# A change to a kernel

A Trainium2 kernel in Tile for eight cores. Each change is traced through the code before it is run; then its result is given, and at the end why.

## The inputs

From the reference program:

~~~python
kernel_name = 'mk_cond_seq_d2_seqx_r2_c563f6'
~~~

The reference program's inputs, by name, type and shape, before any split over the cores:

~~~text
x: bfloat16 [8, 512, 512]
cond_2048: bfloat16 [8, 1024]
mask_BxSx1_fk1: bfloat16 [8, 512, 1]
mask_BxS_ff1: bfloat16 [8, 512]
L0_cond_ln_w: bfloat16 [512]
L0_cond_ln_b: bfloat16 [512]
L0_cond_Wq: bfloat16 [512, 512]
L0_cond_bq: bfloat16 [512]
L0_cond_Wk: bfloat16 [512, 512]
L0_cond_bk: bfloat16 [512]
L0_cond_Wv: bfloat16 [512, 512]
L0_cond_bv: bfloat16 [512]
L0_cond_W_emb: bfloat16 [1024, 1024]
L0_cond_b_emb: bfloat16 [1024]
L0_cond_ln2_w: bfloat16 [512]
L0_cond_ln2_b: bfloat16 [512]
L0_cond_W_out: bfloat16 [512, 512]
L0_cond_b_out: bfloat16 [512]
L1_cond_norm_w: bfloat16 [512]
L1_cond_norm_b: bfloat16 [512]
L1_cond_q_w: bfloat16 [512, 512]
L1_cond_q_b: bfloat16 [512]
L1_cond_k_w: bfloat16 [512, 512]
L1_cond_k_b: bfloat16 [512]
L1_cond_v_w: bfloat16 [512, 512]
L1_cond_v_b: bfloat16 [512]
L1_cond_emb_w: bfloat16 [1024, 1024]
L1_cond_emb_b: bfloat16 [1024]
L1_cond_sb_norm_w: bfloat16 [512]
L1_cond_sb_norm_b: bfloat16 [512]
L1_cond_out_w: bfloat16 [512, 512]
L1_cond_out_b: bfloat16 [512]
~~~

## The kernel

This version passes the check below. Parts that the changes do not touch are left out, as marked.

~~~python
from concourse import bass, mybir
from concourse.libnrt import PhysicalAddress, get_dma_mask_from_physical, logical_to_physical_core_id
BF = mybir.dt.bfloat16
F32 = mybir.dt.float32
ALU = mybir.AluOpType
ACTF = mybir.ActivationFunctionType
AX = mybir.AxisListType
P = 128
T = 512
D = 512
NT = 4
EPS = 1e-5
def input_shard_spec():
    b = ("core_a", "core_b", "hbm")
    return {
        "x": (b, None, None),
        "cond_2048": (b, None),
        "mask_BxSx1_fk1": (b, None, None),
        "mask_BxS_ff1": (b, None),
    }
SAFE_LO, SAFE_HI = 1e-30, 1e30
SAFE_SCORE2 = 3600.0
def kernel(tc, ins, outs):
    nc = tc.nc
    out = outs[0]
    V, S, G, PE = nc.vector, nc.scalar, nc.gpsimd, nc.tensor
    branch_engines = [mybir.EngineType.PE, mybir.EngineType.DVE, mybir.EngineType.Activation]
    import contextlib
    with contextlib.ExitStack() as ctx:
        cst = ctx.enter_context(tc.sbuf_pool(name="cst", bufs=1))
# ... lines 31 to 36 left out
        def bank(dt=F32):
            if dt == F32:
                return psB.tile([P, 512], F32, name="bk", tag="bk")
            return psB.tile([P, 1024], BF, name="bkh", tag="bk")
        x_sb = act.tile([P, NT, D], BF, name="x_sb")
# ... lines 42 to 58 left out
        rowsA = cst.tile([16, P], BF, name="rowsA")
        rowsB = cst.tile([64, P], BF, name="rowsB")
        NA = load_rows(rowsA, ["L0_cond_ln_w", "L0_cond_ln_b", "mask_BxSx1_fk1", "L0_cond_bq"], nc.scalar, 0)
        def load_w(name, eng, pieces=2, tag=None):
            w = wp.tile([P, 4, D], BF, name="w_" + name, tag=tag or name)
            src = ins[name].rearrange("(c p) d -> p c d", p=P)
            step = 4 // pieces
            for i in range(pieces):
                eng.dma_start(out=w[:, i * step:(i + 1) * step, :], in_=src[:, i * step:(i + 1) * step, :])
            return w
        def load_bc(ap, name, eng):
            t_ = cst.tile([P, D], BF, name=name)
            eng.dma_start(out=t_[:], in_=ap.to_broadcast([P, D]))
            return t_
# ... lines 73 to 80 left out
        NB = load_rows(rowsB, ["mask_BxS_ff1", "cond_2048", "L0_cond_ln2_w", "L0_cond_ln2_b", "L0_cond_b_emb",
                               "L1_cond_norm_w", "L1_cond_norm_b", "L1_cond_q_b", "L1_cond_k_b",
                               "L1_cond_sb_norm_w", "L1_cond_sb_norm_b", "L1_cond_emb_b"], nc.sync, NA)
        def load_emb(name, eng):
            w = wp.tile([P, 8, 2 * D], BF, name="we_" + name)
            src = ins[name].rearrange("(c p) d -> p c d", p=P)
            for i in range(4):
                eng.dma_start(out=w[:, 2 * i:2 * i + 2, :], in_=src[:, 2 * i:2 * i + 2, :])
            return w
        we0 = load_emb("L0_cond_W_emb", nc.sync)
        wo0 = load_w("L0_cond_W_out", nc.sync, 1)
        bq0r = cst.tile([1, D], BF, name="bq0r")
# ... lines 93 to 97 left out
        we1 = load_emb("L1_cond_emb_w", nc.sync)
# ... lines 99 to 103 left out
        warm = cst.tile([P, D], BF, name="warm")
        V.memset(warm[:], 0.0)
        mhalf = cst.tile([P, NT], F32, name="mhalf")
        V.memset(mhalf[:], -0.5)
        ones1 = cst.tile([1, P], BF, name="ones1")
        V.memset(ones1[:], 1.0)
        onesc = cst.tile([P, 1], BF, name="onesc")
        V.memset(onesc[:], 1.0)
        mean = cst.tile([P, P], BF, name="mean")
        V.memset(mean[:], 1.0 / P)
        tiny = cst.tile([P, 1], F32, name="tiny")
        S.activation(out=tiny[:], in_=mhalf[:, 0:1], func=ACTF.Exp)
        ident = cst.tile([P, P], BF, name="ident")
# ... lines 117 to 119 left out
        pair = cst.tile([P, 2], BF, name="pair")
# ... lines 121 to 123 left out
        heads = cst.tile([P, 4], BF, name="heads")
# ... lines 125 to 127 left out
        att_bd = cst.tile([P, 4, P], BF, name="att_bd")
        V.memset(att_bd[:], 0.0)
        def keep_busy(n):
            wps = bank()
            for i in range(n):
                PE.matmul(wps[:], lhsT=warm[:, :P], rhs=warm[:], start=True, stop=True)
        keep_busy(13)
        colA = cst.tile([P, NA], F32, name="colA")
        colB = cst.tile([P, NB], F32, name="colB")
        def columns(rows, n, col):
            colp = bank(BF)
            PE.transpose(colp[:, :n], rows[:n, :], ident[:n, :n])
            S.activation(out=col[:], in_=colp[:, :n], func=ACTF.Copy)
        def cvs(name):
            a, r = where[name]
            return colA[:, a:a + r] if a < NA else colB[:, a - NA:a - NA + r]
        def cv(name, c):
            return cvs(name)[:, c:c + 1]
        class Norm:
            def __init__(self, src, z, tag, zsrc=None, chunks=1):
                self.src, self.z, self.tag, self.chunks = src, z, tag, chunks
                self.zsrc = src if zsrc is None else zsrc
                self.st = rot.tile([P, chunks, 6], F32, name="stt", tag="stt" + tag)
                join(self)
            def moments(self):
                for k in range(self.chunks):
                    self.chunk(k)
            def chunk(self, k):
                w = D // self.chunks
                V.bn_stats(out=self.st[:, k, :], in_=self.src[:, k * w:(k + 1) * w])
            def gathered(self):
                V.bn_aggr(out=self.mv, in_=self.st[:])
            def apply(self):
                V.tensor_scalar(out=self.z, in0=self.zsrc, scalar1=self.mv[:, 0:1], scalar2=self.rs, op0=ALU.subtract, op1=ALU.mult)
        def join(*norms):
            n, tag = len(norms), norms[0].tag
            mv = rot.tile([P, n, 2], F32, name="mv", tag="mv%d" % n + tag)
            rs = rot.tile([P, n], F32, name="rs", tag="rs%d" % n + tag)
            for i, n_ in enumerate(norms):
                n_.all_mv, n_.all_rs = mv, rs
                n_.mv, n_.rs = mv[:, i, :], rs[:, i:i + 1]
        def rstd(norm):
            V.tensor_scalar(out=norm.all_rs[:], in0=norm.all_mv[:, :, 1], scalar1=EPS, scalar2=None, op0=ALU.add)
            G.tensor_tensor(out=norm.all_rs[:], in0=norm.all_rs[:], in1=mhalf[:, :norm.all_rs.shape[1]], op=ALU.pow)
        def stats(*norms):
            join(*norms)
            for f in (Norm.moments, Norm.gathered):
                for n_ in norms:
                    f(n_)
            rstd(norms[0])
        def turned(z, tiles):
            wd = P * len(tiles)
            tps = [bank(BF), bank(BF)]
            for i, t in enumerate(tiles):
                for c in range(4):
                    o = (c % 2) * wd + i * P
                    PE.transpose(tps[c // 2][:, o:o + P], z[:, t, c * P:(c + 1) * P], ident[:])
            return tps
        def transposed(z, w, b, dst, tiles, only_dve=False):
            wd = P * len(tiles)
            n0 = tiles[0] * P
            tps = turned(z, tiles)
            for c in (0, 2, 1, 3):
                src = tps[c // 2][:, (c % 2) * wd:(c % 2 + 1) * wd]
                d = dst[:, c, n0:n0 + wd]
                if c < 2 or only_dve:
                    V.tensor_scalar(out=d, in0=src, scalar1=w(c), scalar2=b(c), op0=ALU.mult, op1=ALU.add)
                else:
                    S.activation(out=d, in_=src, func=ACTF.Identity, scale=w(c), bias=b(c))
        def mask_weight(mbc, name, tag):
            mm = cst.tile([P, 1], F32, name="mm" + tag)
            V.tensor_reduce(out=mm[:], in_=mbc[:], axis=AX.X, op=ALU.max)
            em = cst.tile([P, NT], F32, name="em" + tag)
            V.tensor_scalar(out=em[:], in0=cvs(name), scalar1=mm[:], scalar2=1e6, op0=ALU.subtract, op1=ALU.mult)
            emb = cst.tile([P, NT], BF, name="embb" + tag)
            S.activation(out=emb[:], in_=em[:], func=ACTF.Exp)
            emv = cst.tile([P, NT], F32, name="emv" + tag)
            V.tensor_tensor(out=emv[:], in0=emb[:], in1=cvs(name), op=ALU.mult)
            return mm, emb, emv
        def value_bias(bv, emv, tag):
            bvm = act.tile([P, NT, D], BF, name="bvm" + tag, tag="bvm" + tag)
            for t in range(NT):
                G.tensor_tensor(out=bvm[:, t, :], in0=bv[:], in1=emv[:, t:t + 1].to_broadcast([P, D]), op=ALU.mult)
            return bvm
        def all_true(good, n, total, tag):
            rows = good.shape[0]
            fp = bank()
            PE.matmul(fp[0:1, :n], lhsT=onesc[:rows, :], rhs=good, start=True, stop=True)
            cnt = cst.tile([1, 1], F32, name="cnt" + tag)
            V.tensor_reduce(out=cnt[:], in_=fp[0:1, :n], axis=AX.X, op=ALU.add)
            flag = cst.tile([1, 1], mybir.dt.int32, name="flag" + tag)
            V.tensor_scalar(out=flag[:], in0=cnt[:], scalar1=total - 0.5, scalar2=None, op0=ALU.is_lt)
            return flag
        def unsafe(flag, label, engines=branch_engines):
            return tc.If(nc.values_load(flag[0:1, 0:1], engines=engines, min_val=0, max_val=1), label=label, preferred_fallthrough_block=False)
        def with_bias(src, bo, tag):
            xb = act.tile([P, NT - 1, D], BF, name="xb" + tag, tag="xb")
            for t in range(NT - 1):
                G.tensor_tensor(out=xb[:, t, :], in0=src[:, t, :], in1=bo[:], op=ALU.add)
            return xb
        z0 = act.tile([P, NT, D], BF, name="z0", tag="z")
        xnT = act.tile([P, 4, T], BF, name="xnT", tag="xnT")
        ek = act.tile([P, NT, D], BF, name="ek", tag="e1")
        vv = act.tile([P, NT, D], BF, name="vv", tag="e3")
        eqT = act.tile([P, 4, T], BF, name="eqT", tag="e2")
        sums = cst.tile([P, 36], F32, name="sums")
        rec = cst.tile([P, 36], F32, name="rec")
        y0 = act.tile([P, NT, D], BF, name="y0", tag="e4")
        lnw, lnb = (lambda c: cv("L0_cond_ln_w", c)), (lambda c: cv("L0_cond_ln_b", c))
        def key(t):
            kp = bank()
            for c in range(4):
                PE.matmul(kp[:], lhsT=xnT[:, c, t * P:(t + 1) * P], rhs=wk0[:, c, :], start=(c == 0), stop=(c == 3))
            S.activation(out=ek[:, t, :], in_=kp[:], func=ACTF.Exp)
        def query(j):
            qp = bank()
            for c in range(4):
                PE.matmul(qp[:], lhsT=wq0[:, c, j * P:(j + 1) * P], rhs=xnT[:, c, :], start=(c == 0), stop=(c == 3))
            S.activation(out=eqT[:, j, :], in_=qp[:], func=ACTF.Exp, bias=cv("L0_cond_bq", j))
        def value0(t):
            vp = bank()
            for c in range(4):
                PE.matmul(vp[:], lhsT=xnT[:, c, t * P:(t + 1) * P], rhs=wv0[:, c, :], start=(c == 0), stop=(c == 3))
            V.scalar_tensor_tensor(out=vv[:, t, :], in0=vp[:], scalar=emv0[:, t:t + 1], in1=bvm0[:, t, :], op0=ALU.mult, op1=ALU.add)
        n0 = [Norm(x_sb[:, t, :], z0[:, t, :], "a%d" % t) for t in range(NT)]
        join(n0[0], n0[1])
# ... lines 254 to 284 left out
        V.tensor_copy(out=sums[:, 0:4], in_=sp[:, 0:4])
        V.reciprocal(out=rec[:, 0:4], in_=sums[:, 0:4])
# ... lines 287 to 292 left out
        sig = cst.tile([P, 8], F32, name="sig")
        S.activation(out=sig[:], in_=cvs("cond_2048"), func=ACTF.Tanh, scale=0.5)
        V.tensor_scalar(out=sig[:], in0=sig[:], scalar1=1.0, scalar2=0.5, op0=ALU.add, op1=ALU.mult)
        silb = cst.tile([P, 8], BF, name="silb")
        V.tensor_tensor(out=silb[:], in0=sig[:], in1=cvs("cond_2048"), op=ALU.mult)
        query(1)
        def mix_k():
            ap_ = bank()
            for j in range(4):
                for t in range(NT):
                    PE.matmul(ap_[:, j * P:(j + 1) * P], lhsT=ek[:, t, j * P:(j + 1) * P], rhs=vv[:, t, j * P:(j + 1) * P],
                              start=(t == 0), stop=(t == 3))
            ap3 = ap_[:].rearrange("p (j l) -> p j l", j=4)
            for hh in range(2):
                sl = slice(64 * hh, 64 * hh + 64)
                V.tensor_tensor(out=att_bd[sl, :, sl], in0=ap3[sl, :, sl],
                                in1=rec[sl, 0:4].unsqueeze(2).to_broadcast([64, 4, 64]), op=ALU.mult)
        def mixed(t):
            yp = bank()
            for j in range(4):
                PE.matmul(yp[:, j * P:(j + 1) * P], lhsT=eqT[:, j, t * P:(t + 1) * P], rhs=att_bd[:, j, :], start=True, stop=True)
            V.tensor_tensor(out=y0[:, t, :].rearrange("p (h d) -> p h d", h=8), in0=yp[:].rearrange("p (h d) -> p h d", h=8),
                            in1=rec[:, 4 + 8 * t:12 + 8 * t].unsqueeze(2).to_broadcast([P, 8, 64]), op=ALU.mult)
        mix_k()
        query(2)
        query(3)
        va = act.tile([P, NT, 16, 33], BF, name="va")
# ... lines 320 to 323 left out
        for j in range(4):
            for t in range(NT):
                o = t * 8 + 2 * j
                PE.matmul(sq_[:, o:o + 2], lhsT=eqT[:, j, t * P:(t + 1) * P], rhs=pair[:], start=True, stop=True)
        V.tensor_copy(out=sums[:, 4:36], in_=sq_[:, 0:32])
        good = cst.tile([P, 36], BF, name="good")
        low = cst.tile([P, 36], BF, name="low")
        V.reciprocal(out=rec[:, 4:36], in_=sums[:, 4:36])
        V.tensor_scalar(out=low[:], in0=sums[:], scalar1=SAFE_LO, scalar2=None, op0=ALU.is_gt)
        V.scalar_tensor_tensor(out=good[:], in0=sums[:], scalar=SAFE_HI, in1=low[:], op0=ALU.is_lt, op1=ALU.mult)
        mixed(0)
        flag0 = all_true(good[:], 36, 36.0 * P, "0")
        mixed(1)
        def condition(we, be, tag):
            ep = bank()
            for j in range(8):
                for c in range(8):
                    PE.matmul(ep[:, j:j + 1], lhsT=we[:, c, j * P:(j + 1) * P], rhs=silb[:, c:c + 1], start=(c == 0), stop=(c == 7))
            e = cst.tile([P, 8], F32, name="e" + tag)
            V.tensor_tensor(out=e[:], in0=ep[:, :8], in1=cvs(be), op=ALU.add)
            return e
        def style_begin(out, t, res, bo, cols):
            PE.matmul(out, lhsT=mean[:], rhs=bo[:, cols], start=True, stop=False)
            PE.matmul(out, lhsT=ident[:], rhs=res[:, t, cols], start=False, stop=False)
        opa = psA.tile([P, 1024], F32, name="opa", tag="st")
        opb = psA.tile([P, 1024], F32, name="opb", tag="st")
        halves = [slice(0, 512), slice(512, 1024)]
        op0 = [(opa, opb)[t // 2][:, halves[t % 2]] for t in range(NT)]
        for t in range(NT):
            style_begin(op0[t], t, x_sb, bo0, slice(0, D))
        with unsafe(flag0, "l0"):
            mb = fbk.tile([1, T], F32, name="mb", tag="f_s")
            V.tensor_scalar(out=mb[:], in0=m0bc[0:1, :], scalar1=mm0[0:1, :], scalar2=1e6, op0=ALU.subtract, op1=ALU.mult)
            mbhi = fbk.tile([1, T], BF, name="mbhi", tag="f_p")
            V.tensor_copy(out=mbhi[:], in_=mb[:])
            mblo = fbk.tile([1, T], BF, name="mblo", tag="f_lo")
            V.tensor_tensor(out=mblo[:], in0=mb[:], in1=mbhi[:], op=ALU.subtract)
            fmax = fbk.tile([P, 8], F32, name="fmax", tag="f_max")
            for j in range(4):
# ... lines 363 to 365 left out
                PE.matmul(kp[:], lhsT=ones1[:], rhs=mbhi[:], start=False, stop=False)
                PE.matmul(kp[:], lhsT=ones1[:], rhs=mblo[:], start=False, stop=True)
                V.tensor_reduce(out=fmax[:, j:j + 1], in_=kp[:], axis=AX.X, op=ALU.max, negate=True)
                fe = fbk.tile([P, T], BF, name="fe", tag="f_e")
                S.activation(out=fe[:], in_=kp[:], func=ACTF.Exp, bias=fmax[:, j:j + 1], accum_out=sums[:, j:j + 1])
                tp = bank(BF)
                for t in range(NT):
                    PE.transpose(tp[:, t * P:(t + 1) * P], fe[:, t * P:(t + 1) * P], ident[:])
                V.tensor_copy(out=ek[:, :, j * P:(j + 1) * P], in_=tp[:, :512].rearrange("p (t d) -> p t d", t=4))
            for t in range(NT):
                qp = bank()
                for c in range(4):
                    PE.matmul(qp[:], lhsT=xnT[:, c, t * P:(t + 1) * P], rhs=wq0[:, c, :], start=(c == 0), stop=False)
                PE.matmul(qp[:], lhsT=ones1[:], rhs=bq0r[:], start=False, stop=True)
                q3 = qp[:].rearrange("p (h d) -> p h d", h=8)
                fm = fbk.tile([P, 8], F32, name="fm", tag="f_max")
                V.tensor_reduce(out=fm[:], in_=q3, axis=AX.X, op=ALU.max)
                fq = fbk.tile([P, D], F32, name="fq", tag="f_q")
                V.tensor_tensor(out=fq[:].rearrange("p (h d) -> p h d", h=8), in0=q3,
                                in1=fm[:].unsqueeze(2).to_broadcast([P, 8, 64]), op=ALU.subtract)
                fe = fbk.tile([P, D], BF, name="feq", tag="f_e")
                S.activation(out=fe[:], in_=fq[:], func=ACTF.Exp)
                V.tensor_reduce(out=sums[:, 4 + 8 * t:12 + 8 * t], in_=fe[:].rearrange("p (h d) -> p h d", h=8), axis=AX.X, op=ALU.add)
                tp = bank(BF)
                for j in range(4):
                    PE.transpose(tp[:, j * P:(j + 1) * P], fe[:, j * P:(j + 1) * P], ident[:])
                V.tensor_copy(out=eqT[:, :, t * P:(t + 1) * P], in_=tp[:, :512].rearrange("p (j n) -> p j n", j=4))
                vp = bank()
                for c in range(4):
                    PE.matmul(vp[:], lhsT=xnT[:, c, t * P:(t + 1) * P], rhs=wv0[:, c, :], start=(c == 0), stop=(c == 3))
                V.tensor_tensor(out=vv[:, t, :], in0=vp[:], in1=bv0[:], op=ALU.add)
                V.tensor_scalar(out=vv[:, t, :], in0=vv[:, t, :], scalar1=cv("mask_BxSx1_fk1", t), scalar2=None, op0=ALU.mult)
            V.reciprocal(out=rec[:], in_=sums[:])
            mix_k()
            mixed(0)
            mixed(1)
        def conditioned(e, lw, lb, tag):
            A = cst.tile([P, 4], F32, name="A" + tag)
            B = cst.tile([P, 4], F32, name="B" + tag)
            V.scalar_tensor_tensor(out=A[:], in0=e[:, 0:4], scalar=1.0, in1=cvs(lw), op0=ALU.add, op1=ALU.mult)
            V.scalar_tensor_tensor(out=B[:], in0=e[:, 0:4], scalar=1.0, in1=cvs(lb), op0=ALU.add, op1=ALU.mult)
            V.tensor_tensor(out=B[:], in0=B[:], in1=e[:, 4:8], op=ALU.add)
            return A, B
        class Stylize:
            def __init__(self, y, z, tiles, A, B, wo, res, dst, tag, halves=False):
                self.__dict__.update(y=y, z=z, tiles=tiles, A=A, B=B, wo=wo, res=res, dst=dst, tag=tag, halves=halves)
                self.w = len(tiles) * P
            def stats(self):
                self.nm = [Norm(self.y[:, t, :], self.z[:, t, :], self.tag + str(i)) for i, t in enumerate(self.tiles)]
                stats(*self.nm)
            def apply(self):
                for n_ in self.nm:
                    n_.apply()
            def turn(self):
                w, A, B = self.w, self.A, self.B
                self.sT = rot.tile([P, 4, w], BF, name="sT", tag="sT")
                tps = turned(self.z, self.tiles)
                tp = [tps[c // 2][:, (c % 2) * w:(c % 2 + 1) * w] for c in range(4)]
                if not self.halves:
                    for c in range(4):
                        S.activation(out=self.sT[:, c, :], in_=tp[c], func=ACTF.Silu, scale=A[:, c:c + 1], bias=B[:, c:c + 1])
                    return
                self.u = rot.tile([P, 4, w], BF, name="u", tag="u")
                for c in range(4):
                    V.tensor_scalar(out=self.u[:, c, :], in0=tp[c], scalar1=A[:, c:c + 1], scalar2=B[:, c:c + 1], op0=ALU.mult, op1=ALU.add)
            def gate(self):
                th = rot.tile([P, 4, self.w], BF, name="th", tag="th", bufs=1)
                S.activation(out=th[:], in_=self.u[:], func=ACTF.Tanh)
                V.scalar_tensor_tensor(out=self.sT[:], in0=th[:], scalar=1.0, in1=self.u[:], op0=ALU.add, op1=ALU.mult)
            def project(self, i, half):
                t = self.tiles[i]
                if half == 0:
                    self.op = bank()
                for c in (2 * half, 2 * half + 1):
                    PE.matmul(self.op[:], lhsT=self.sT[:, c, i * P:(i + 1) * P], rhs=self.wo[:, c, :], start=(c == 0), stop=(c == 3))
                if half == 1:
                    V.tensor_tensor(out=self.dst(t), in0=self.op[:], in1=self.res(t), op=ALU.add)
            def finish(self, out, i, cols):
                for c in range(4):
                    PE.matmul(out, lhsT=self.sT[:, c, i * P:(i + 1) * P], rhs=self.wo[:, c, cols], start=False, stop=(c == 3))
        parts = {}
        def value(t, half):
            if half == 0:
                parts["v"] = bank()
            vp = parts["v"]
            for c in (2 * half, 2 * half + 1):
                PE.matmul(vp[:], lhsT=xnT1[:, c, t * P:(t + 1) * P], rhs=wv1[:, c, :], start=(c == 0), stop=(c == 3))
            if half == 1:
                V.scalar_tensor_tensor(out=va[:, t, :, 0:32], in0=vp[:].rearrange("p (h d) -> p h d", h=16), scalar=emv1[:, t:t + 1],
                                       in1=bvm1[:, t, :].rearrange("p (h d) -> p h d", h=16), op0=ALU.mult, op1=ALU.add)
        nrm = cst.tile([P, 2], BF, name="nrm")
        sqq = act.tile([P, 4, T], BF, name="sqq", tag="e1")
        sqk = act.tile([P, 4, T], BF, name="sqk", tag="e3")
        half_a, half_b, whole = slice(0, 256), slice(256, 512), slice(0, 512)
        def project_q(j, r, act=False):
            pp = bank()
            w = r.stop - r.start
            for c in range(4):
                PE.matmul(pp[:, :w], lhsT=wq1[:, c, j * P:(j + 1) * P], rhs=xnT1[:, c, r], start=(c == 0), stop=(c == 3))
            if act:
                S.activation(out=qT[:, j, r], in_=pp[:, :w], func=ACTF.Identity, bias=cv("L1_cond_q_b", j))
            else:
                V.tensor_scalar(out=qT[:, j, r], in0=pp[:, :w], scalar1=cv("L1_cond_q_b", j), scalar2=None, op0=ALU.add)
            G.tensor_tensor(out=sqq[:, j, r], in0=qT[:, j, r], in1=qT[:, j, r], op=ALU.mult)
        def project_k(j, r, act=False, cs=(0, 1, 2, 3)):
            if cs[0] == 0:
                parts["k"] = bank()
            pp = parts["k"]
            w = r.stop - r.start
            for c in cs:
                PE.matmul(pp[:, :w], lhsT=wk1[:, c, j * P:(j + 1) * P], rhs=xnT1[:, c, r], start=(c == 0), stop=(c == 3))
            if cs[-1] < 3:
                return
            if act:
                S.activation(out=kT[:, j, r], in_=pp[:, :w], func=ACTF.Identity, bias=cv("L1_cond_k_b", j))
            else:
                V.tensor_scalar(out=kT[:, j, r], in0=pp[:, :w], scalar1=cv("L1_cond_k_b", j), scalar2=None, op0=ALU.add)
            G.tensor_tensor(out=sqk[:, j, r], in0=kT[:, j, r], in1=kT[:, j, r], op=ALU.mult)
        def norms(i):
            np_ = bank()
            for j in range(4):
                for t in range(NT):
                    o = 16 * j + 4 * t
                    PE.matmul(np_[:, o:o + 4], lhsT=(sqq, sqk)[i][:, j, t * P:(t + 1) * P], rhs=heads[:], start=True, stop=True)
            V.tensor_reduce(out=nrm[:, i:i + 1], in_=np_[:, :64], axis=AX.X, op=ALU.max)
        def bound_rows():
            bp = bank()
            for i in range(2):
                PE.matmul(bp[0:1, i * P:(i + 1) * P], lhsT=nrm[:, i:i + 1], rhs=ident[:], start=True, stop=True)
            nm = cst.tile([1, 2], F32, name="nm")
            V.tensor_reduce(out=nm[:], in_=bp[0:1, :2 * P].rearrange("o (i p) -> o i p", i=2), axis=AX.X, op=ALU.max)
            bnd = cst.tile([1, 1], F32, name="bnd")
            V.tensor_tensor(out=bnd[:], in0=nm[:, 0:1], in1=nm[:, 1:2], op=ALU.mult)
            ok = cst.tile([1, 1], F32, name="ok")
            V.tensor_scalar(out=ok[:], in0=bnd[:], scalar1=SAFE_SCORE2, scalar2=None, op0=ALU.is_lt)
            flag = cst.tile([1, 1], mybir.dt.int32, name="flag1")
            V.tensor_scalar(out=flag[:], in0=ok[:], scalar1=0.5, scalar2=None, op0=ALU.is_lt)
            return flag
        x1 = act.tile([P, NT, D], BF, name="x1")
        z1 = act.tile([P, NT, D], BF, name="z1", tag="z")
        z2 = act.tile([P, NT, D], BF, name="z2", tag="z2")
        xnT1 = act.tile([P, 4, T], BF, name="xnT1", tag="xnT")
        kT = act.tile([P, 4, T], BF, name="kT", tag="e2")
        qT = act.tile([P, 4, T], BF, name="qT")
        Ah1 = cst.tile([P, 4], F32, name="Ah1")
        Bh1 = cst.tile([P, 4], F32, name="Bh1")
        full1 = []
        def style_weights():
            e1 = condition(we1, "L1_cond_emb_b", "1")
            A1, B1 = conditioned(e1, "L1_cond_sb_norm_w", "L1_cond_sb_norm_b", "1")
            V.tensor_scalar(out=Ah1[:], in0=A1[:], scalar1=0.5, scalar2=None, op0=ALU.mult)
            V.tensor_scalar(out=Bh1[:], in0=B1[:], scalar1=0.5, scalar2=None, op0=ALU.mult)
            full1.extend((A1, B1))
        n1 = [Norm(y0[:, t, :], z1[:, t, :], "b%d" % t) for t in range(NT)]
        sa = Stylize(y0, z1, [0, 1], None, None, wo0, None, None, "b")
        sb = Stylize(y0, z1, [2, 3], None, None, wo0, None, None, "b")
        full = slice(0, D)
        n2 = [Norm(op0[t], z2[:, t, :], "c%d" % t, zsrc=None if t < 2 else x1[:, t, :]) for t in range(NT)]
        S.activation(out=tiny[:], in_=rec[:, 0:1], func=ACTF.Silu)
        stats(n1[0], n1[1])
        mixed(2)
        n1[0].apply()
        n1[1].apply()
        e0 = condition(we0, "L0_cond_b_emb", "0")
        A0, B0 = conditioned(e0, "L0_cond_ln2_w", "L0_cond_ln2_b", "0")
        sa.A = sb.A = A0
        sa.B = sb.B = B0
        mixed(3)
        keep_busy(1)
        sa.turn()
        keep_busy(4)
        stats(n1[2], n1[3])
        n1[2].apply()
        n1[3].apply()
        sa.finish(op0[0], 0, full)
        sa.finish(op0[1], 1, full)
        sb.turn()
        style_weights()
        stats(n2[0], n2[1])
        S.activation(out=tiny[:], in_=sb.sT[:, 3, 0:1], func=ACTF.Exp)
        n2[0].apply()
        n2[1].apply()
        sb.finish(op0[2], 0, full)
        sb.finish(op0[3], 1, full)
        lnw1, lnb1 = (lambda c: cv("L1_cond_norm_w", c)), (lambda c: cv("L1_cond_norm_b", c))
        transposed(z2, lnw1, lnb1, xnT1, [0, 1])
        stats(n2[2], n2[3])
        for t in range(NT):
            S.activation(out=x1[:, t, :], in_=op0[t], func=ACTF.Copy)
        project_k(0, half_a, True)
        project_q(0, half_a)
        n2[2].apply()
        n2[3].apply()
        project_k(1, half_a, True)
        project_q(1, half_a)
        ctx1.close()
        y1 = act.tile([P, NT, D], BF, name="y1", tag="z2")
        z3 = act.tile([P, NT, D], BF, name="z3", tag="z")
        o_sb = act.tile([P, NT, D], BF, name="o_sb", tag="e4")
        recv = act.tile([P, 7, NT, D], BF, name="recv")
        def attention_true_max(tiles):
            mb = fbk.tile([P, T], F32, name="mb1", tag="f_q")
            V.tensor_scalar(out=mb[:], in0=m1bc[:], scalar1=mm1[:], scalar2=1e6, op0=ALU.subtract, op1=ALU.mult)
            fv = act.tile([P, NT, D], BF, name="fv", tag="e1")
            mcol = cvs("mask_BxS_ff1")
            xt = xnT1[:].rearrange("p c (t n) -> p c t n", t=NT)
            hf = fbk.tile([P, 4], F32, name="hf", tag="f_h")
            V.tensor_copy(out=hf[:], in_=heads[:])
            def one(ap):
                return ap.rearrange("p o n -> p (o n)")
            with tc.For_i(0, NT, 1) as t:
                vp = bank()
                for c in range(4):
                    PE.matmul(vp[:], lhsT=one(xt[:, c, bass.ds(t, 1), :]), rhs=wv1[:, c, :], start=(c == 0), stop=(c == 3))
                V.tensor_tensor(out=vp[:], in0=vp[:], in1=bv1[:], op=ALU.add)
                V.tensor_scalar(out=one(fv[:, bass.ds(t, 1), :]), in0=vp[:], scalar1=mcol[:, bass.ds(t, 1)], scalar2=None, op0=ALU.mult)
            with tc.For_i(0, 4, 1) as g:
                kg = one(kT[:, bass.ds(g, 1), :])
                with tc.For_i(0, 4, 1) as h:
                    for t in tiles:
                        sp_ = bank()
                        qg = fbk.tile([P, P], BF, name="qg", tag="f_g")
                        V.tensor_scalar(out=qg[:], in0=one(qT[:, bass.ds(g, 1), t * P:(t + 1) * P]), scalar1=hf[:, bass.ds(h, 1)],
                                        scalar2=None, op0=ALU.mult)
                        PE.matmul(sp_[:], lhsT=qg[:], rhs=kg, start=True, stop=True)
                        fs = fbk.tile([P, T], F32, name="fs", tag="f_s")
                        V.tensor_tensor(out=fs[:], in0=sp_[:], in1=mb[:], op=ALU.add)
                        fm = fbk.tile([P, 2], F32, name="fm1", tag="f_max")
                        V.tensor_reduce(out=fm[:, 0:1], in_=fs[:], axis=AX.X, op=ALU.max, negate=True)
                        fe = fbk.tile([P, T], BF, name="fe1", tag="f_e")
                        S.activation(out=fe[:], in_=fs[:], func=ACTF.Exp, bias=fm[:, 0:1], accum_out=fm[:, 1:2])
                        tp = bank(BF)
                        for m in range(NT):
                            PE.transpose(tp[:, m * P:(m + 1) * P], fe[:, m * P:(m + 1) * P], ident[:])
                        fp = fbk.tile([P, T], BF, name="fp1", tag="f_p")
                        V.tensor_copy(out=fp[:], in_=tp[:, :512])
                        yp = bank()
                        def heads_of(ap):
                            ap = ap.rearrange("p (g h d) -> p g h d", g=4, h=4)[:, bass.ds(g, 1), bass.ds(h, 1), :]
                            return ap.rearrange("p o u d -> p (o u d)")
                        for m in range(NT):
                            PE.matmul(yp[:, 0:32], lhsT=fp[:, m * P:(m + 1) * P], rhs=heads_of(fv[:, m, :]), start=(m == 0), stop=(m == 3))
                        V.reciprocal(out=fm[:, 0:1], in_=fm[:, 1:2])
                        V.tensor_scalar(out=heads_of(y1[:, t, :]), in0=yp[:, 0:32], scalar1=fm[:, 0:1], scalar2=None, op0=ALU.mult)
        od = out.rearrange("b (t p) d -> p b t d", p=P)
        blocks = [[0, 1], [2], [3]]
        last = len(blocks) - 1
        nlast = Norm(y1[:, 3, :], z3[:, 3, :], "e", chunks=4)
        class Group:
            def __init__(self, bi, g):
                self.bi, self.g, self.tiles = bi, g, blocks[bi]
                self.n = len(self.tiles)
                self.pt = None
            def alloc(self):
                if self.pt is None:
                    self.pt = rot.tile([P, 4, 4, self.n * P], BF, name="pt", tag="pt", bufs=3)
            def values(self, h):
                if h == 0:
                    if (self.bi, self.g) == (last, 3):
                        hold = psA.tile([P, 1024], F32, name="hold", tag="st")
                        self.yp = hold[:, :132].rearrange("p (i h d) -> p i h d", i=1, h=4)
                    else:
                        self.yp = psB.tile([P, self.n, 4, 33], F32, name="yp", tag="bk")
                for i in range(self.n):
                    for m in range(4):
                        mm = PE.matmul(self.yp[:, i, h, :], lhsT=self.pt[:, h, m, i * P:(i + 1) * P], rhs=va[:, m, self.g * 4 + h, :],
                                  start=(m == 0), stop=(m == 3))
                if h == 3 and (self.bi, self.g) != (last, 3):
                    self.normalize()
            def normalize(self):
                    rc = rot.tile([P, self.n, 4, 1], F32, name="rc", tag="rc")
                    V.reciprocal(out=rc[:], in_=self.yp[:, :, :, 32:33])
                    for i, t in enumerate(self.tiles):
                        V.tensor_tensor(out=y1[:, t, self.g * P:(self.g + 1) * P].rearrange("p (h d) -> p h d", h=4), in0=self.yp[:, i, :, 0:32],
                                        in1=rc[:, i, :, :].to_broadcast([P, 4, 32]), op=ALU.mult)
                    if self.bi == last:
                        nlast.chunk(self.g)
        class Step:
            def __init__(self, grp, k):
                self.grp = grp
                self.h = 2 * (k % 2)
                w = 4 // grp.n
                self.ms = range(k // 2 * w, (k // 2 + 1) * w)
            def scores(self):
                g, n = self.grp.g, self.grp.n
                n0, w = self.grp.tiles[0] * P, n * P
                self.st = psA.tile([P, 1024], F32, name="st", tag="st")
                for i, m in enumerate(self.ms):
                    for h in (self.h, self.h + 1):
                        hr = slice(32 * h, 32 * h + 32)
                        o = 512 * (h - self.h) + i * w
                        PE.matmul(self.st[:, o:o + w], lhsT=kT[hr, g, m * P:(m + 1) * P], rhs=qT[hr, g, n0:n0 + w], start=True, stop=True)
            def exp(self):
                self.grp.alloc()
                S.activation(out=self.grp.pt[:, self.h:self.h + 2, self.ms[0]:self.ms[-1] + 1, :].rearrange("p h m n -> p h (m n)"),
                             in_=self.st[:].rearrange("p (h c) -> p h c", h=2), func=ACTF.Exp)
        groups = [[Group(bi, g) for g in range(4)] for bi in range(len(blocks))]
        order = [(0, g, k) for ks in ((0, 1), (2, 3)) for g in (0, 1) for k in ks]
        for bi in range(len(blocks)):
            for g in range(4):
                order += [(bi, g, k) for k in range(2 * len(blocks[bi])) if (bi, g, k) not in order]
        steps = [Step(groups[bi][g], k) for bi, g, k in order]
        done_at = {(bi, g): i for i, (bi, g, k) in enumerate(order)}
        NS = len(steps)
        fill = {k: [] for k in range(NS + 8)}
        flag1, xb1 = [], []
        def at(k, f, *args):
            fill[k].append((f, args))
        def values_all(grp):
            for h in range(4):
                grp.values(h)
        def branch(bi):
            with unsafe(flag1[0], "l1_%d" % bi, mybir.ALL_ENGINES):
                attention_true_max(blocks[bi])
                if bi == last:
                    for k in range(3):
                        nlast.chunk(k)
                    gl = groups[last][3]
                    V.tensor_copy(out=gl.yp[:, 0, :, 0:32], in_=y1[:, 3, 3 * P:4 * P].rearrange("p (h d) -> p h d", h=4))
                    V.memset(gl.yp[:, 0, :, 32:33], 1.0)
        sty = [Stylize(y1, z3, tiles, full1[0] if bi == last else Ah1, full1[1] if bi == last else Bh1, wo1,
                       lambda t: xb1[0][:, t, :], lambda t: o_sb[:, t, :], "d%d" % bi, halves=bi < last)
               for bi, tiles in enumerate(blocks)]
        with tc.collective(replica_groups=[list(range(8))], shared_outs=[recv[:]], sems=len(blocks) + 1) as cc:
            def gather(bi):
# ... lines 691 to 693 left out
                def slot(mask):
                    return bi + 1 if split and mask != 0xffff else bi
                for arm in tc.SwitchCoreId([mybir.EngineType.Pool, mybir.EngineType.SP]):
                    rank = arm.logical % 8
                    root = logical_to_physical_core_id(arm.logical - rank, arm.node_id_4, trn_type="TRN2")
                    if rank == 0:
# ... lines 700 to 704 left out
                        for k in (bi, bi + 1):
# ... lines 706 to 709 left out
                            for r in ranks:
                                if runs and runs[-1][1] == r:
                                    runs[-1][1] = r + 1
                                else:
                                    runs.append([r, r + 1])
                            cc.wait_inc(cc.sems[k], sum(bin(masks[r]).count("1") for r in ranks),
                                        acquire=[recv[:, a - 1:b - 1, sl, :] for a, b in runs])
# ... lines 717 to 724 left out
            lo, hi = (0, 1), (2, 3)
            at(0, lambda: transposed(z2, lnw1, lnb1, xnT1, [2, 3], True))
            at(0, value, 0, 0)
            at(1, value, 0, 1)
            at(1, project_k, 0, half_b)
            at(2, value, 1, 0)
            at(3, project_k, 1, half_b)
            at(3, value, 1, 1)
            at(4, project_k, 2, whole, False, lo)
            at(4, project_k, 2, whole, False, hi)
            at(5, project_q, 2, half_a)
            at(5, value, 2, 0)
            at(6, value, 2, 1)
            at(6, project_k, 3, whole, False, lo)
            at(7, project_k, 3, whole, False, hi)
            at(7, value, 3, 0)
            at(8, value, 3, 1)
            at(8, project_q, 3, half_a)
            at(9, project_q, 0, half_b)
            at(9, project_q, 1, half_b)
            at(10, project_q, 2, half_b)
            at(11, project_q, 3, half_b)
            at(13, norms, 1)
            at(14, norms, 0)
            at(10, lambda: xb1.append(with_bias(x1, bo1, "1")))
            at(15, lambda: flag1.append(bound_rows()))
            for gs in groups:
                for grp in gs:
                    k = done_at[(grp.bi, grp.g)]
                    for h in range(4):
                        if grp.n == 2 and grp.g < 2:
                            at((10 + h // 2, 12)[grp.g], grp.values, h)
                        elif grp.n == 2 and grp.g == 2:
                            at(13 + h // 2, grp.values, h)
                        else:
                            at(k - 1 + h // 2, grp.values, h)
            for bi in range(last):
                k = done_at[(bi, 3)] + 1
                fill[k][:0] = [(branch, (bi,)), (sty[bi].stats, ())]
                d = len(blocks[bi]) - 1
                at(k + 1 + d, sty[bi].apply)
                at(k + 2 + d, sty[bi].turn)
                at(k + 4 + d, sty[bi].gate)
                for i in range(len(blocks[bi])):
                    at(k + 5 + d + 2 * i, sty[bi].project, i, 0)
                    at(k + 6 + d + 2 * i, sty[bi].project, i, 1)
                at(k + 6 + 3 * d, gather, bi)
            for k in range(14, NS - 1):
                at(k, keep_busy, 1)
            with tc.manual_schedule(engines={mybir.EngineType.PE, mybir.EngineType.Activation, mybir.EngineType.DVE, mybir.EngineType.Pool}):
                steps[0].scores()
                steps[1].scores()
                for k in range(NS):
                    steps[k].exp()
                    if k + 2 < NS:
                        steps[k + 2].scores()
                    for f, args in fill[k]:
                        f(*args)
                for k in range(NS, NS + 8):
                    for f, args in fill[k]:
                        f(*args)
                opl = psA.tile([P, 1024], F32, name="opl", tag="st")
                ops = [opl[:, 0:512], opl[:, 512:1024]]
                cols = [slice(0, 256), slice(256, 512)]
                for k in range(2):
                    style_begin(ops[k][:, :256], 3, x1, bo1, cols[k])
                branch(last)
                groups[last][3].normalize()
                S.activation(out=tiny[:], in_=groups[last][3].pt[:, 3, 3, 0:1], func=ACTF.Silu)
                nlast.gathered()
                rstd(nlast)
# ... lines 796 to 800 left out
                V.tensor_copy(out=o_sb[:, 3, cols[0]], in_=ops[0][:, :256])
                S.activation(out=o_sb[:, 3, cols[1]], in_=ops[1][:, :256], func=ACTF.Copy)
                gather(last)
~~~

## The check

Each version is built for the chip and then run in the instruction-level simulator with its race detector on. The run must end, and the outputs must be finite and agree with the reference within bounds. A version can fail by a data race, a semaphore race, a deadlock, NaN or inf, wrong values, a read of memory that it has not written, or a refusal by the build. The simulator fills memory that was never written with NaN and refuses most reads of bytes that still belong to an earlier tile. Tile gives a tile its slot at its first write; tiles of one tag take their slots in the order in which the code first writes them, while other ready work may be reordered; a deadlock over slots is found when the kernel is built.

## Change 1, to the kernel above

~~~diff
--- before.py
+++ after.py
@@ -340,8 +340,7 @@
                 for c in range(8):
                     PE.matmul(ep[:, j:j + 1], lhsT=we[:, c, j * P:(j + 1) * P], rhs=silb[:, c:c + 1], start=(c == 0), stop=(c == 7))
             e = cst.tile([P, 8], F32, name="e" + tag)
-            V.tensor_tensor(out=e[:], in0=ep[:, :8], in1=cvs(be), op=ALU.add)
-            return e
+            return ep, e, be
         def style_begin(out, t, res, bo, cols):
             PE.matmul(out, lhsT=mean[:], rhs=bo[:, cols], start=True, stop=False)
             PE.matmul(out, lhsT=ident[:], rhs=res[:, t, cols], start=False, stop=False)
@@ -399,7 +398,9 @@
             mix_k()
             mixed(0)
             mixed(1)
-        def conditioned(e, lw, lb, tag):
+        def conditioned(ep_e, lw, lb, tag):
+            ep, e, be = ep_e
+            V.tensor_tensor(out=e[:], in0=ep[:, :8], in1=cvs(be), op=ALU.add)
             A = cst.tile([P, 4], F32, name="A" + tag)
             B = cst.tile([P, 4], F32, name="B" + tag)
             V.scalar_tensor_tensor(out=A[:], in0=e[:, 0:4], scalar=1.0, in1=cvs(lw), op0=ALU.add, op1=ALU.mult)
@@ -453,7 +454,7 @@
             if half == 1:
                 V.scalar_tensor_tensor(out=va[:, t, :, 0:32], in0=vp[:].rearrange("p (h d) -> p h d", h=16), scalar=emv1[:, t:t + 1],
                                        in1=bvm1[:, t, :].rearrange("p (h d) -> p h d", h=16), op0=ALU.mult, op1=ALU.add)
-        nrm = cst.tile([P, 2], BF, name="nrm")
+        nrm = cst.tile([P, 3], BF, name="nrm")
         sqq = act.tile([P, 4, T], BF, name="sqq", tag="e1")
         sqk = act.tile([P, 4, T], BF, name="sqk", tag="e3")
         half_a, half_b, whole = slice(0, 256), slice(256, 512), slice(0, 512)
@@ -483,24 +484,24 @@
             G.tensor_tensor(out=sqk[:, j, r], in0=kT[:, j, r], in1=kT[:, j, r], op=ALU.mult)
         def norms(i):
             np_ = bank()
+            ts = (range(NT), range(2), range(2, NT))[i]
+            n = 0
             for j in range(4):
-                for t in range(NT):
-                    o = 16 * j + 4 * t
-                    PE.matmul(np_[:, o:o + 4], lhsT=(sqq, sqk)[i][:, j, t * P:(t + 1) * P], rhs=heads[:], start=True, stop=True)
-            V.tensor_reduce(out=nrm[:, i:i + 1], in_=np_[:, :64], axis=AX.X, op=ALU.max)
-        def bound_rows():
+                for t in ts:
+                    PE.matmul(np_[:, n:n + 4], lhsT=(sqk, sqq, sqq)[i][:, j, t * P:(t + 1) * P], rhs=heads[:], start=True, stop=True)
+                    n += 4
+            V.tensor_reduce(out=nrm[:, i:i + 1], in_=np_[:, :n], axis=AX.X, op=ALU.max)
+        def bound_rows(i):
             bp = bank()
-            for i in range(2):
-                PE.matmul(bp[0:1, i * P:(i + 1) * P], lhsT=nrm[:, i:i + 1], rhs=ident[:], start=True, stop=True)
-            nm = cst.tile([1, 2], F32, name="nm")
+            for o, c in enumerate((0, i)):
+                PE.matmul(bp[0:1, o * P:(o + 1) * P], lhsT=nrm[:, c:c + 1], rhs=ident[:], start=True, stop=True)
+            nm = cst.tile([1, 2], F32, name="nm%d" % i)
             V.tensor_reduce(out=nm[:], in_=bp[0:1, :2 * P].rearrange("o (i p) -> o i p", i=2), axis=AX.X, op=ALU.max)
-            bnd = cst.tile([1, 1], F32, name="bnd")
-            V.tensor_tensor(out=bnd[:], in0=nm[:, 0:1], in1=nm[:, 1:2], op=ALU.mult)
-            ok = cst.tile([1, 1], F32, name="ok")
-            V.tensor_scalar(out=ok[:], in0=bnd[:], scalar1=SAFE_SCORE2, scalar2=None, op0=ALU.is_lt)
-            flag = cst.tile([1, 1], mybir.dt.int32, name="flag1")
+            ok = cst.tile([1, 1], F32, name="ok%d" % i)
+            V.tensor_scalar(out=ok[:], in0=nm[:, 0:1], scalar1=nm[:, 1:2], scalar2=SAFE_SCORE2, op0=ALU.mult, op1=ALU.is_lt)
+            flag = cst.tile([1, 1], mybir.dt.int32, name="flag1%d" % i)
             V.tensor_scalar(out=flag[:], in0=ok[:], scalar1=0.5, scalar2=None, op0=ALU.is_lt)
-            return flag
+            flag1.append(flag)
         x1 = act.tile([P, NT, D], BF, name="x1")
         z1 = act.tile([P, NT, D], BF, name="z1", tag="z")
         z2 = act.tile([P, NT, D], BF, name="z2", tag="z2")
@@ -510,8 +511,7 @@
         Ah1 = cst.tile([P, 4], F32, name="Ah1")
         Bh1 = cst.tile([P, 4], F32, name="Bh1")
         full1 = []
-        def style_weights():
-            e1 = condition(we1, "L1_cond_emb_b", "1")
+        def style_weights(e1):
             A1, B1 = conditioned(e1, "L1_cond_sb_norm_w", "L1_cond_sb_norm_b", "1")
             V.tensor_scalar(out=Ah1[:], in0=A1[:], scalar1=0.5, scalar2=None, op0=ALU.mult)
             V.tensor_scalar(out=Bh1[:], in0=B1[:], scalar1=0.5, scalar2=None, op0=ALU.mult)
@@ -540,24 +540,27 @@
         sa.finish(op0[0], 0, full)
         sa.finish(op0[1], 1, full)
         sb.turn()
-        style_weights()
+        e1 = condition(we1, "L1_cond_emb_b", "1")
         stats(n2[0], n2[1])
         S.activation(out=tiny[:], in_=sb.sT[:, 3, 0:1], func=ACTF.Exp)
         n2[0].apply()
         n2[1].apply()
+        style_weights(e1)
+        for t in (0, 1):
+            S.activation(out=x1[:, t, :], in_=op0[t], func=ACTF.Copy)
         sb.finish(op0[2], 0, full)
         sb.finish(op0[3], 1, full)
         lnw1, lnb1 = (lambda c: cv("L1_cond_norm_w", c)), (lambda c: cv("L1_cond_norm_b", c))
         transposed(z2, lnw1, lnb1, xnT1, [0, 1])
         stats(n2[2], n2[3])
-        for t in range(NT):
+        project_k(0, half_a, True)
+        project_q(0, half_a, True)
+        for t in (2, 3):
             S.activation(out=x1[:, t, :], in_=op0[t], func=ACTF.Copy)
-        project_k(0, half_a, True)
-        project_q(0, half_a)
+        project_k(1, half_a, True)
+        project_q(1, half_a)
         n2[2].apply()
         n2[3].apply()
-        project_k(1, half_a, True)
-        project_q(1, half_a)
         ctx1.close()
         y1 = act.tile([P, NT, D], BF, name="y1", tag="z2")
         z3 = act.tile([P, NT, D], BF, name="z3", tag="z")
@@ -566,7 +569,7 @@
         def attention_true_max(tiles):
             mb = fbk.tile([P, T], F32, name="mb1", tag="f_q")
             V.tensor_scalar(out=mb[:], in0=m1bc[:], scalar1=mm1[:], scalar2=1e6, op0=ALU.subtract, op1=ALU.mult)
-            fv = act.tile([P, NT, D], BF, name="fv", tag="e1")
+            fv = act.tile([P, NT, D], BF, name="fv", tag="e3")
             mcol = cvs("mask_BxS_ff1")
             xt = xnT1[:].rearrange("p c (t n) -> p c t n", t=NT)
             hf = fbk.tile([P, 4], F32, name="hf", tag="f_h")
@@ -675,7 +678,7 @@
             for h in range(4):
                 grp.values(h)
         def branch(bi):
-            with unsafe(flag1[0], "l1_%d" % bi, mybir.ALL_ENGINES):
+            with unsafe(flag1[min(bi, 1)], "l1_%d" % bi, mybir.ALL_ENGINES):
                 attention_true_max(blocks[bi])
                 if bi == last:
                     for k in range(3):
@@ -740,22 +743,22 @@
             at(7, value, 3, 0)
             at(8, value, 3, 1)
             at(8, project_q, 3, half_a)
-            at(9, project_q, 0, half_b)
-            at(9, project_q, 1, half_b)
-            at(10, project_q, 2, half_b)
-            at(11, project_q, 3, half_b)
-            at(13, norms, 1)
-            at(14, norms, 0)
+            for j in range(4):
+                at(12 + 2 * j, project_q, j, half_b)
+            at(10, norms, 0)
+            at(11, norms, 1)
+            at(13, bound_rows, 1)
+            at(21, norms, 2)
+            at(22, bound_rows, 2)
             at(10, lambda: xb1.append(with_bias(x1, bo1, "1")))
-            at(15, lambda: flag1.append(bound_rows()))
             for gs in groups:
                 for grp in gs:
                     k = done_at[(grp.bi, grp.g)]
                     for h in range(4):
                         if grp.n == 2 and grp.g < 2:
-                            at((10 + h // 2, 12)[grp.g], grp.values, h)
+                            at((9, 10 + h // 2)[grp.g], grp.values, h)
                         elif grp.n == 2 and grp.g == 2:
-                            at(13 + h // 2, grp.values, h)
+                            at(12 + h // 2, grp.values, h)
                         else:
                             at(k - 1 + h // 2, grp.values, h)
             for bi in range(last):
@@ -769,7 +772,7 @@
                     at(k + 5 + d + 2 * i, sty[bi].project, i, 0)
                     at(k + 6 + d + 2 * i, sty[bi].project, i, 1)
                 at(k + 6 + 3 * d, gather, bi)
-            for k in range(14, NS - 1):
+            for k in (13, 15, 17, 19, 20, 21, 26, 27, 28):
                 at(k, keep_busy, 1)
             with tc.manual_schedule(engines={mybir.EngineType.PE, mybir.EngineType.Activation, mybir.EngineType.DVE, mybir.EngineType.Pool}):
                 steps[0].scores()
~~~

### Trace

1. Hunks in order.
 - `condition` returns `(ep, e, be)`; the add into `e` moves into `conditioned`. Touches one psB "bk" bank, held longer.
 - `nrm` grows from 2 to 3 bf16 columns.
 - `norms(i)` selects `(sqk, sqq, sqq)[i]` over t sets 0-3, 0-1, 2-3; `bound_rows(i)` uses columns 0 and i, makes `nm%d`, `ok%d`, `flag1%d`, and appends to `flag1`.
 - `style_weights(e1)` is split from `condition(we1, ...)`; the x1 copies split into t=0,1 and t=2,3; `project_q(0, half_a, True)` goes to ScalarE; the n2[2], n2[3] applies move later.
 - `fv` moves from tag "e1" to "e3".
 - `branch` uses `flag1[min(bi, 1)]`.
 - The fill table moves: q half_b at 12, 14, 16, 18; norms at 10, 11, 21; bounds at 13, 22; values of groups 0-2 earlier; `keep_busy` at nine slots.

2. Deferred add. Could `ep` lose its bank, or `e` be read unwritten? For tag "0", `conditioned` follows `condition` directly. For tag "1", between the matmuls and `style_weights(e1)` stand `stats(n2[0], n2[1])`, the tiny Exp and two applies; none calls `bank()`. The next psB tiles come from `turned`, after the add in program order, and the add waits only for `ep` and `colB`. `e[:, 0:4]` is read just after `V.tensor_tensor(out=e[:], in0=ep[:, :8], in1=cvs(be), op=ALU.add)`. One PSUM and one SBUF input on VectorE is allowed by the Trainium skill's PSUM page (at most one tensor input from PSUM). Both callers pass the tuple. Closed.

3. x1 copies. `op0[0]` and `op0[1]` are the halves of opa, finished by `sa.finish(op0[0], 0, full)` and `sa.finish(op0[1], 1, full)` with stop at c=3. The copies come after those lines. n2[0] and n2[1] also read opa on VectorE, so ScalarE and VectorE may want one bank; Tile's bank tracker serializes a same-bank pair of two engines. For t=2,3 the copies follow `sb.finish`, and `n2[2].apply()` reads `x1[:, 2, :]` after its copy. `transposed(z2, ..., [2, 3], True)` sits in fill 0, after both applies. opa and opb have all their readers before `steps[0].scores()` needs a psA slot. The order holds.

4. `project_q(0, half_a, True)`: its bool named `act` hides the pool only inside that function, which allocates only through `bank()`. The ACTIVATE reads PSUM with a [P,1] bias and writes bf16 to SBUF; legal. `xnT1` columns 0-255 come from `transposed(..., [0, 1])` before it.

5. Run the step order. Block 0: steps 0-7 interleave groups 0 and 1; done_at is (0,0)=5, (0,1)=7, (0,2)=11, (0,3)=15. Block 1 takes 16-23 and block 2 takes 24-31; NS=32. Scores of step k+2 are issued in trip k before `fill[k]`. Is q half_b ready for tile 2?
 - Step 16 (g=0), scored in trip 14: `project_q(0, half_b)` is in fill 12.
 - Step 18 (g=1), trip 16: fill 14.
 - Step 20 (g=2), trip 18: fill 16.
 - Step 22 (g=3), trip 20: fill 18.
 Tile 3 begins with step 24 in trip 22, later than all four. Block 0 uses only half_a: g=2 needs q by trip 6 (fill 5), and g=3 by trip 10 (fill 8). No step reads an unwritten column.

6. Norm inputs. `norms(0)` at 10 reads all of sqk: half_a of j=0,1 before the loop, half_b at fills 1 and 3, j=2 at 4, j=3 at 7. `norms(1)` at 11 reads sqq tiles 0,1: the last half_a is fill 8. `norms(2)` at 21 reads tiles 2,3: the last is fill 18. n ends at 64, 32 and 32, and each reduce covers exactly `np_[:, :n]`. Each four-column matmul starts its own group in disjoint columns; clearing the written bits leaves data, so earlier columns survive. `bound_rows(1)` reads nrm columns 0 and 1 at 13; `bound_rows(2)` reads 0 and 2 at 22. All written.

7. The fused scalar: `scalar1=nm[:, 1:2], scalar2=SAFE_SCORE2, op0=ALU.mult, op1=ALU.is_lt` gives (kmax·qmax) < 3600, the same test as before. An fp32 pointer with an immediate has the form of `scalar1=mm[:], scalar2=1e6`. `flag1` is bound before any fill runs. The first flag arrives in fill 13, before branch(0) at 16; the second in 22, before branch(1) at 24; branch(2) uses index 1. Flag 1 bounds queries of tiles 0,1 and flag 2 bounds tiles 2,3, matching the blocks. The added cst tiles are a few bytes; the total is not formable, since the pools' lines are left out.

8. Does `fv` clobber something? Under "e1" it would collide with sqq, which is now written until 18 and read at 21, while branch(0) stands at 16. Under "e3" the chain is vv, sqk, fv. vv's last reader is `mix_k` in layer 0; sqk's last PE reader is `norms(0)` in fill 10. The shapes [P,4,512] and [P,4,512] match. Branches 1 and 2 only replace an earlier fv. The true-max path for block 0 reads qT in columns 0-255 and all of kT, both complete. This suspicion ends with the tag change itself.

9. `pt`, bufs=3, first written at exp.
 - g0, g1, g2 take slots at steps 0, 2, 8.
 - g3 at step 12 needs g0's readers: values in fill 9.
 - (1,0) at 16 needs g1: fills 10-11. (1,1) at 18 needs g2: fills 12-13. (1,2) at 20 needs g3: fills 14-15.
 - The last, (2,3) at 30, needs (2,0): fills 24-25.
 Each release precedes its exp in issue order. g0's exps end at step 5 and `value(3, 1)` at fill 8, so values at 9 have pt and va. g1 ends at 7 and g2's exps at 11, so their values at 10 and 12 are ready.

10. psB holding under the manual order. Each `bank()` here goes through tag "bk", whose bufs line is left out. Fill 9 opens and closes one yp. Fill 10 leaves g1's yp open; fill 11 adds the norms bank, reduced at once, then closes it. Fill 12 runs `project_q` then opens g2's yp; 13 adds `bp` and closes. Fill 14 opens g3's and 15 closes it, so nothing is open at branch(0). Fill 22: `bp` is finished before (1,3)'s yp and `self.op` open; 23 closes both; nothing is open at branch(1). In the fills listed here at most two are open with one transient; the old fill at 22 reached the same with `keep_busy`. No PE write waits on a release placed behind it.

11. Cross-engine cycle? PE at `norms(2)` waits for Pool's squares, the last issued in fill 18; Pool before that does `with_bias` and the `rstd` pow of sty[0], which need VectorE work from fill 16. VectorE waits there on no PE work later than fill 18. No back edge. Gather placement (25, 30 and the tail) is unchanged; its left-out body is not judged. Fewer `keep_busy` calls change no value that anything reads.

12. Weighing: no fault was found. The riskiest new access is the late read and write of sqq across branch(0), closed by `tag="e3"` on fv together with `at(10, norms, 0)`. Second is q half_b before step 16, closed by `at(12 + 2 * j, project_q, j, half_b)`. The remaining doubt lies in unseen pool sizes and builder behaviour. The version is expected to pass.

Verdict before the run: it passes the check (chance of passing: 86 in 100).

### Result

The version passed the check.

## Why change 1 passed

A near version deadlocked:

~~~text
concourse.bass_interp.DeadlockException: Deadlock detected!
Tile fv_1500 (needed by I-1497, BassTileConditionalBlock from kernel.py::681) is waiting for a slot of tag 'e1' of pool 'act' (bufs=1); all of that tag's slots are held by sqq_721.
If the tiles on a line above must be live at the same time, raise bufs= for their tag or give some of them another tag.
Core 0, ins I-1602, InstBNStats from kernel.py::157 deadlocked waiting for instruction I-1569, InstTensorScalarPtr from kernel.py::612 to complete in instruction I-1602
[cut]
~~~

From that version to this one:

~~~diff
--- before.py
+++ after.py
@@ -570,5 +570,5 @@
             mb = fbk.tile([P, T], F32, name="mb1", tag="f_q")
             V.tensor_scalar(out=mb[:], in0=m1bc[:], scalar1=mm1[:], scalar2=1e6, op0=ALU.subtract, op1=ALU.mult)
-            fv = act.tile([P, NT, D], BF, name="fv", tag="e1")
+            fv = act.tile([P, NT, D], BF, name="fv", tag="e3")
             mcol = cvs("mask_BxS_ff1")
             xt = xnT1[:].rearrange("p c (t n) -> p c t n", t=NT)
~~~

The riskiest place is the slot that `fv` takes inside `branch(0)`, which stands at the front of fill 16. The change splits the query norms. `project_q(j, half_b)` now writes `sqq` in fills 12, 14, 16 and 18, and `at(21, norms, 2)` reads it after that branch. In the kernel before the change, tag "e1" was safe for `fv`: `at(14, norms, 0)` had read all of `sqq` before fill 16.

`fv = act.tile([P, NT, D], BF, name="fv", tag="e3")` keeps the new order legal. The "e3" slot last belonged to `sqk`, and its last reader is now `at(10, norms, 0)`.

The near version differs in that one tag. Its message says that `fv_1500` waits for a slot of 'e1' in pool 'act' (bufs=1), held by `sqq_721`. The slot frees only after `norms(2)`, which the manual order places behind the branch that needs it. The `InstBNStats` wait is likely the statistics on `y1`, queued behind the branch's own writes.

The deciding rule comes from the message and the tag lines: a tag with one slot gives it on only after the last access to the earlier tile. A deadlock that Tile finds while building leaves nothing to reach a chip.

The trace in hindsight. The forecast was right. Step 8 decided it: under "e1" `fv` would meet `sqq`, written until fill 18 and read at 21, while `branch(0)` stands at 16; under "e3" it follows `sqk`, last read in fill 10. The near version's message confirms exactly that collision. One clause of step 11 is too wide: `with_bias` stands in fill 10 and reads `x1`, which ScalarE copied before the loop, so only the `rstd` pow needs VectorE work from fill 16; the step's conclusion stands. The recount agrees: NS=32, nine `keep_busy` slots, n ending at 64, 32 and 32, branches at 16 and 24.

Step 10 did not see the "bk" bufs line, and step 11 left the body of `gather` unjudged. The pass settles, for the simulator, the doubt over pool sizes that step 12 kept open.

To carry over. When a change moves reads or writes of a tile past a conditional block under a manual schedule, list every tile first written inside that block and check that any previous holder of its single-slot tag that was written before the block has its last access before the block.
